# A change to a kernel

A Trainium2 kernel in raw Bass. Each change is traced through the code before it is run; then its result is given, and at the end why.

## The inputs

From the reference program:

~~~python
kernel_name = 'mk_gnn_ffn_d2_gnn_r8_3bb911'
~~~

The reference program's inputs, by name, type and shape:

~~~text
x: float32 [12500, 256]
src: int32 [212500]
dst: int32 [212500]
edge_weight: float32 [212500]
L0_gnn_W1: float32 [256, 64]
L0_gnn_b1: float32 [64]
L0_gnn_W2: float32 [64, 32]
L0_gnn_b2: float32 [32]
L0_gnn_Wd1: float32 [32, 64]
L0_gnn_bd1: float32 [64]
L0_gnn_Wd2: float32 [64, 256]
L0_gnn_bd2: float32 [256]
L0_ffn_sW1: float32 [256, 256]
L0_ffn_sb1: float32 [256]
L0_ffn_sW2: float32 [256, 128]
L0_ffn_sb2: float32 [128]
L0_ffn_sW3: float32 [128, 256]
L0_ffn_sb3: float32 [256]
L0_ffn_eW1: float32 [4, 256, 128]
L0_ffn_eb1: float32 [4, 128]
L0_ffn_eW2: float32 [4, 128, 64]
L0_ffn_eb2: float32 [4, 64]
L0_ffn_eW3: float32 [4, 64, 256]
L0_ffn_eb3: float32 [4, 256]
L0_ffn_gW: float32 [256, 4]
L0_ffn_gb: float32 [4]
L1_gnn_W: float32 [256, 256]
L1_gnn_attn_l: float32 [8, 32]
L1_gnn_attn_r: float32 [8, 32]
L1_ffn_attention_mask: float32 [8, 1, 1, 512]
L1_ffn_wr: float32 [256, 1]
L1_ffn_br: float32 [1]
L1_ffn_w1: float32 [256, 1024]
L1_ffn_b1: float32 [1024]
L1_ffn_w2: float32 [1024, 256]
L1_ffn_b2: float32 [256]
~~~

## The kernel

This version passes the check below. Parts that the changes do not touch are left out, as marked.

~~~python
import numpy as np
import concourse.bass as bass
from concourse import mybir
from contextlib import ExitStack
F32, BF16, I32 = mybir.dt.float32, mybir.dt.bfloat16, mybir.dt.int32
ALU, ACT, AX = mybir.AluOpType, mybir.ActivationFunctionType, mybir.AxisListType
P = 128
N, D = 12500, 256
E = 212500
TILES = -(-E // P)
TB = -(-TILES // P)
GW = 4
# ... lines 13 to 16 left out
SECT = 8
UNROLL = 4 * SECT
BLOCKS = -(-(TILES + WIN - 1) // UNROLL)
STEPS = BLOCKS * UNROLL
QUAD = 4
WBITS = 7
assert W <= 1 << WBITS
SB = -(-STEPS // P)
SP = SB * P
assert (STEPS - 1) - (TILES - 1) < W
# ... lines 27 to 35 left out
class Own:
    def __init__(self, eng, sem):
        self.eng, self.sem, self.base, self.k = eng, sem, 0, 0
# ... lines 39 to 41 left out
    def wait(self, back=0):
        self.eng.wait_ge(self.sem, self.base + self.k - back)
# ... lines 44 to 48 left out
    def turn(self, start, it, per):
        self.base, self.k = start + it * per, 0
    def finish(self, start, times, per):
        assert self.k == per, (self.k, per)
        self.base, self.k = start + times * per, 0
def over_groups(eng, body):
    with eng.Fori(0, GROUPS // 2) as gg:
# ... lines 56 to 103 left out
def schedule(nc, K, src, dst, ew):
    with Phase(nc, "sch") as ph:
# ... lines 106 to 120 left out
        shifted = ph.sb("shifted", [1, SP // QUAD], I32)
# ... lines 122 to 129 left out
        tile_ready, gathered = ph.sem("tile_ready"), ph.sem("gathered")
# ... lines 131 to 159 left out
        def _(pool):
# ... lines 161 to 166 left out
            for i in range(SB):
                pool.indirect_dma_start(out=se[:, i, :], out_offset=None, in_=K.etd,
                                        in_offset=bass.IndirectOffsetOnAxis(ap=tcol[:, i:i + 1], axis=0)
                                        ).then_inc(gathered, 16)
        @block.vector
        def _(dve):
# ... lines 173 to 191 left out
            own.did(dve.tensor_scalar(nwin[:, :], K.wcol[:, :], float(-P), None, ALU.mult))
# ... lines 193 to 197 left out
            quads = wrow[0:1, :].rearrange("a (q i) -> a q i", i=QUAD)
            own.then(dve.tensor_copy(K.wpack[0:1, :], quads[:, :, 0]))
            for i in range(1, QUAD):
                own.then(dve.tensor_scalar(shifted[0:1, :], quads[:, :, i], WBITS * i, None, ALU.logical_shift_left))
                own.then(dve.tensor_tensor(K.wpack[0:1, :], K.wpack[0:1, :], shifted[0:1, :], ALU.bitwise_or))
            dve.wait_ge(gathered, 16 * SB)
# ... lines 204 to 208 left out
            own.then(dve.tensor_tensor(key[:, :, :], key[:, :, :], val[:, :, :], ALU.mult))
            own.then(dve.tensor_scalar(val[:, :, :], se[:, :, P:2 * P], float(P), None, ALU.is_lt))
            dve.tensor_tensor(key[:, :, :], key[:, :, :], val[:, :, :], ALU.mult).then_inc(key_ready, 1)
# ... lines 212 to 234 left out
        def _(act):
            for i in range(SB):
                act.wait_ge(tp_done, i + 1)
                src_t = tp[i % 3][:, :].rearrange("p (a s) -> p a s", a=3)
                act.activation(K.edges[:, :, i * P:(i + 1) * P], src_t[:, 0:2, :], ACT.Copy)
                act.activation(K.ew[:, i * P:(i + 1) * P], src_t[:, 2, :], ACT.Copy).then_inc(tp_free, 1)
def degrees(nc, K):
    U, NB = UNROLL // 2, 2 * BLOCKS
    with Phase(nc, "deg") as ph:
# ... lines 244 to 263 left out
        def _(dve):
# ... lines 265 to 272 left out
            with dve.Fori(0, NB) as b:
# ... lines 274 to 283 left out
            dve.wait_ge(part_free, NB + 2)
# ... lines 285 to 292 left out
            dve.tensor_tensor(K.dis[:, :], deg[:, :], pos_[:, :], ALU.mult)
        @block.tensor
        def _(pe):
# ... lines 296 to 298 left out
            with pe.Fori(0, NB // 2) as bb:
# ... lines 300 to 320 left out
        def _(act):
            with act.Fori(0, NB // 2) as bb:
                for h in range(2):
                    b = bb * 2 + h
                    act.wait_ge(sel_free, b * U + 2 * U)
                    act.activation(parts[:, ds(b * U, U), :],
                                   pd[h][:, :].rearrange("p (s c) -> p s c", c=3), ACT.Copy).then_inc(part_free, 1)
            for i in range(SB):
                act.wait_ge(turned, i + 1)
                act.activation(partT[:, i, :], pt[i % 2][:, :], ACT.Copy).then_inc(turn_kept, 1)
            act.wait_ge(safe, 1)
            act.activation(deg[:, :], deg[:, :], ACT.Sqrt).then_inc(rooted, 1)
def gate(eng, token):
    eng.sem_inc(token, 1)
# ... lines 335 to 343 left out
def rstd_of(nc, K):
    with Phase(nc, f"rstd{nc.next_id()}") as ph:
# ... lines 346 to 348 left out
        def _(act):
            act.wait_ge(eps_ready, 1)
            act.activation(K.rs[:, :], K.mv[:, :, 1], ACT.Sqrt, bias=eps[:, 0:1]).then_inc(rooted, 1)
        @block.vector
        def _(dve):
# ... lines 354 to 357 left out
            own.then(dve.tensor_tensor(K.nmr[:, :], K.mv[:, :, 0], K.rs[:, :], ALU.mult))
            dve.tensor_scalar(K.nmr[:, :], K.nmr[:, :], -1.0, None, ALU.mult)
# ... lines 360 to 387 left out
def normal(act, K, xn, g, done):
    for i in range(GW):
        w = g * GW + i
        ins = act.activation(xn[:, i, :], K.x[:, ds(w, 1), :].rearrange("p a c -> p (a c)"), ACT.Identity,
                             bias=K.nmr[:, ds(w, 1)], scale=K.rs[:, ds(w, 1)])
# ... lines 393 to 398 left out
def first_table(nc, K, w1):
    with Phase(nc, "t1") as ph:
# ... lines 401 to 405 left out
        loaded, normed, turned, kept, mm_done, scaled, stored = (
            ph.sem(x) for x in ("loaded", "normed", "turned", "kept", "mm_done", "scaled", "stored"))
# ... lines 408 to 411 left out
            def body(g, h):
                act.wait_ge(turned, g + 1)
                normal(act, K, xn[h], g, normed)
            over_groups(act, body)
        @block.tensor
        def _(pe):
# ... lines 418 to 420 left out
            def body(g, h):
                pe.wait_ge(normed, g + 1)
                pe.wait_ge(kept, g + 1)
                turn_rows(nc, K, xn[h], px[h], turned)
                pe.wait_ge(kept, g + 3)
                pe.wait_ge(scaled, g + 1)
                for i in range(GW):
                    for k in range(2):
                        ins = nc.tensor.matmul(pm[h][:, i, :], xt[h][:, k, i * P:(i + 1) * P], wt[:, k, :],
                                               start=(k == 0), stop=(k == 1))
                ins.then_inc(mm_done, 1)
            over_groups(pe, body)
        @block.vector
        def _(dve):
            def body(g, h):
                dve.wait_ge(turned, g + 3)
                dve.tensor_copy(xt[h][:, :, :], px[h][:, :, :]).then_inc(kept, 1)
                dve.wait_ge(mm_done, g + 1)
                for i in range(GW):
                    w = g * GW + i
                    ins = dve.tensor_scalar(K.acc1[:, ds(w, 1), :].rearrange("p a c -> p (a c)"), pm[h][:, i, :],
                                            K.dis[:, ds(w, 1)], None, ALU.mult)
                ins.then_inc(scaled, 1)
# ... lines 444 to 450 left out
def take_indices(nc, K, act, idx, slots_used, idx_ready, column):
    with act.Fori(0, BLOCKS) as b:
        for j in range(UNROLL // SECT):
            act.wait_ge(slots_used, b * UNROLL + (j + 1) * SECT)
            act.activation(idx[:, j * SECT:(j + 1) * SECT], column(b, j), ACT.Copy).then_inc(idx_ready, 1)
def gather_rows(pool, table, idx, dest, idx_ready, taken, gathered):
    with pool.Fori(0, BLOCKS) as b:
        for j in range(UNROLL // SECT):
            pool.wait_ge(idx_ready, b * (UNROLL // SECT) + j + 1)
            pool.sem_inc(taken, 1)
            for k in range(j * SECT, (j + 1) * SECT):
                pool.indirect_dma_start(out=dest(k), out_offset=None, in_=table,
                                        in_offset=bass.IndirectOffsetOnAxis(ap=idx[:, k:k + 1], axis=0)
                                        ).then_inc(gathered[k], 16)
def unpack(nc, word):
    return [nc.s_assert_within((word >> (WBITS * i)) & ((1 << WBITS) - 1), 0, W - 1,
                               skip_runtime_bounds_check_because="a step less a tile is a window")
            for i in range(QUAD)]
def quad_windows(eng, K, quad):
    return unpack(eng.bass, eng.value_load(K.wpack[0:1, ds(quad, 1)]))
def graph_sum(nc, K, name, table, acc, C):
    RING = 4
    with Phase(nc, name) as ph:
        idx = ph.sb("idx", [P, UNROLL], I32)
        rows = ph.sb("rows", [P, UNROLL, C])
        sel = ph.sb("sel", [P, RING * QUAD, P])
        pm = [ph.ps(f"pm{i}", [P, QUAD, C]) for i in range(RING)]
        gathered = [ph.sem(f"gathered{k}") for k in range(UNROLL)]
        idx_ready, taken, sel_ready, mm_done, added = (
            ph.sem(x) for x in ("idx_ready", "taken", "sel_ready", "mm_done", "added"))
        block = ph.block()
        @block.scalar
        def _(act):
            take_indices(nc, K, act, idx, mm_done, idx_ready,
                         lambda b, j: K.edges[:, 0, ds(b * UNROLL + j * SECT, SECT)])
        @block.gpsimd
        def _(pool):
            gather_rows(pool, table, idx, lambda k: rows[:, k, :], idx_ready, taken, gathered)
        @block.vector
        def _(dve):
            def select(q, first):
                for i in range(QUAD):
                    s = first + i
                    ins = dve.tensor_scalar(sel[:, q * QUAD + i, :], K.iota[:, :], K.edges[:, 1, ds(s, 1)],
                                            K.ew[:, ds(s, 1)], ALU.is_equal, ALU.mult)
# ... lines 496 to 498 left out
            with dve.Fori(0, BLOCKS) as b:
                for q in range(UNROLL // QUAD):
                    s = b * UNROLL + q * QUAD
                    ws = quad_windows(dve, K, b * (UNROLL // QUAD) + q)
                    select((q + 1) % RING, s + QUAD)
                    dve.wait_ge(mm_done, UNROLL + s + QUAD)
                    for i in range(QUAD):
# ... lines 506 to 509 left out
        def _(pe):
            pe.sem_inc(mm_done, UNROLL)
            with pe.Fori(0, BLOCKS) as b:
                for q in range(UNROLL // QUAD):
                    pe.wait_ge(sel_ready, b * (UNROLL // QUAD) + q + 1)
                    for i in range(QUAD):
                        k = q * QUAD + i
                        pe.wait_ge(gathered[k], b * 16 + 16)
                        ins = nc.tensor.matmul(pm[q % RING][:, i, :], sel[:, (q % RING) * QUAD + i, :],
                                               rows[:, k, :], start=True, stop=True)
                    ins.then_inc(mm_done, QUAD)
def row_bias(sp, tile, bias, sem):
    sp.dma_start(tile, bias.unsqueeze(0).to_broadcast([P, bias.shape[0]])).then_inc(sem, 16)
def scaled_sums(dve, K, u, acc, bias, g):
    for i in range(GW):
        w = g * GW + i
        ins = dve.scalar_tensor_tensor(out=u[:, i, :], in0=acc[:, ds(w, 1), :].rearrange("p a c -> p (a c)"),
                                       scalar=K.dis[:, ds(w, 1)], in1=bias, op0=ALU.mult, op1=ALU.add)
    return ins
def second_table(nc, K, b1, w2):
    with Phase(nc, "t2") as ph:
# ... lines 531 to 536 left out
        loaded, summed, relued, turned, kept, mm_done, scaled, stored, passed = (
            ph.sem(x) for x in ("loaded", "summed", "relued", "turned", "kept", "mm_done", "scaled", "stored",
# ... lines 539 to 541 left out
        def _(dve):
# ... lines 543 to 545 left out
            def body(g, h):
                if not (isinstance(g, int) and g == GROUPS - 1):
                    dve.wait_ge(relued, g + 2)
                    scaled_sums(dve, K, u[1 - h], K.acc1, bt[:, :], g + 1).then_inc(summed, 1)
                dve.wait_ge(mm_done, g + 3)
                for i in range(GW):
                    w = g * GW + i
                    ins = dve.tensor_scalar(K.acc2[:, ds(w, 1), :].rearrange("p a c -> p (a c)"), pm[h][:, i, :],
                                            K.dis[:, ds(w, 1)], None, ALU.mult)
                ins.then_inc(scaled, 1)
            over_groups(dve, body)
        @block.scalar
        def _(act):
            act.sem_inc(turned, 2)
            act.sem_inc(mm_done, 2)
            act.sem_inc(relued, 1)
            def body(g, h):
                act.wait_ge(summed, g + 1)
                act.wait_ge(turned, g + 1)
                act.activation(v[h][:, :, :], u[h][:, :, :], ACT.Relu).then_inc(relued, 1)
                act.wait_ge(turned, g + 3)
                act.wait_ge(mm_done, g + 1)
                act.activation(ht[h][:, :], pt[h][:, :], ACT.Copy).then_inc(kept, 1)
            over_groups(act, body)
        @block.tensor
        def _(pe):
            pe.wait_ge(loaded, 32)
            def body(g, h):
                pe.wait_ge(relued, g + 2)
                gate(pe, passed)
                for i in range(GW):
                    ins = nc.tensor.transpose(pt[h][:, i * P:(i + 1) * P], v[h][:, i, :], K.ident[:, :])
                ins.then_inc(turned, 1)
                pe.wait_ge(kept, g + 1)
                pe.wait_ge(scaled, g + 1)
                for i in range(GW):
                    ins = nc.tensor.matmul(pm[h][:, i, :], ht[h][:, i * P:(i + 1) * P], wt[:, :], start=True, stop=True)
                ins.then_inc(mm_done, 1)
# ... lines 584 to 591 left out
def decode(nc, K, b2, wd1, bd1, wd2, bd2):
    with Phase(nc, "dec") as ph:
# ... lines 594 to 617 left out
        def _(dve):
# ... lines 619 to 623 left out
            def body(g, h):
                own.turn(start, g, 2 * GW + 2)
                if not (isinstance(g, int) and g == GROUPS - 1):
                    dve.wait_ge(relued, g + 2)
                    scaled_sums(dve, K, u[1 - h], K.acc2, bt[:, :], g + 1).then_inc(summed, 1)
                dve.wait_ge(sig_done, g + 1)
                xg = K.x[:, ds(g * GW, GW), :]
                ins = dve.tensor_tensor(xg, xg, sg[h][:, :, :], ALU.add)
                own.then(ins)
                dve.sem_inc(used, 1)
                stats_of(dve, own, K, st, xg, g * GW, GW, passed)
            over_groups(dve, body)
        @block.scalar
        def _(act):
# ... lines 638 to 641 left out
            def body(g, h):
                act.wait_ge(summed, g + 1)
                act.activation(v[h][:, :, :], u[h][:, :, :], ACT.Relu).then_inc(relued, 1)
                act.wait_ge(turned, g + 1)
                act.activation(zt[:, :], pt[:, :], ACT.Copy).then_inc(z_kept, 1)
                act.wait_ge(d_done, g + 1)
                act.activation(dt[0:CH1, :], pd[:, :], ACT.Relu, bias=b1t[:, 0:1]).then_inc(d_kept, 1)
                act.wait_ge(o_done, g + 1)
                act.wait_ge(used, g + 1)
                act.activation(sg[h][:, :, :], po[h][:, :, :], ACT.Sigmoid).then_inc(sig_done, 1)
# ... lines 652 to 655 left out
            def body(g, h):
                pe.wait_ge(relued, g + 2)
                gate(pe, passed)
                for i in range(GW):
                    ins = nc.tensor.transpose(pt[:, i * P:(i + 1) * P], v[h][:, i, :], K.ident[:, :])
                ins.then_inc(turned, 1)
                pe.wait_ge(z_kept, g + 1)
                nc.tensor.matmul(pd[:, :], w1t[:, :], zt[:, :], start=True, stop=True).then_inc(d_done, 1)
                pe.wait_ge(d_kept, g + 1)
                for i in range(GW):
                    ins = nc.tensor.matmul(po[h][:, i, :], dt[:, i * P:(i + 1) * P], w2t[:, :], start=True, stop=True)
                ins.then_inc(o_done, 1)
# ... lines 668 to 670 left out
def mixture(nc, K, a):
    NE, EH1, EH2, SH1, SH2 = 4, 128, 64, 256, 128
    PAIRS = NE * EH2 // P
    with Phase(nc, "moe") as ph:
# ... lines 675 to 704 left out
        S = {x: ph.sem(x) for x in names}
# ... lines 706 to 796 left out
        def _(act):
# ... lines 798 to 801 left out
            def body(g, h):
# ... lines 803 to 808 left out
                act.activation(lg[:, :, :], at(0)[:, 0:GW * NE].rearrange("p (w e) -> p w e", e=NE), ACT.Copy
                               ).then_inc(S["lg_kept"], 1)
                for m in range(2 + NE):
                    act.wait_ge(S["ring_done"], g * FFN_RING + 2 + m)
                    bias = sb1[:, m:m + 1] if m < 2 else eb1[:, m - 2:m - 1]
                    if m == 0:
                        act.wait_ge(S["e2_done"], g + 1)
                    act.activation(h1[:, m, :], at(1 + m)[:, :], ACT.Relu, bias=bias).then_inc(S["h1_kept"], 1)
# ... lines 817 to 820 left out
                act.activation(h2[:, :], at(7)[:, :], ACT.Relu, bias=sb2[:, 0:1]).then_inc(S["h2_kept"], 1)
# ... lines 822 to 824 left out
                act.activation(g5t[:, :], at(8)[0:NE + 1, :], ACT.Copy).then_inc(S["g5t_kept"], 1)
# ... lines 826 to 829 left out
        def _(dve):
# ... lines 831 to 842 left out
            def columns(g, h):
                dve.wait_ge(S["turned"], g + 1)
                dve.tensor_copy(xt[h][:, :, :], px[:, :, :]).then_inc(S["xt_kept"], 1)
            columns(0, 0)
            def body(g, h):
                own.turn(start, g, 18 + 2 * GW + 1)
# ... lines 849 to 856 left out
                own.then(tt(gt[:, :, :], ex[:, :, :], over(sm[:, :]), ALU.mult))
# ... lines 858 to 862 left out
                own.then(tt(eqx[:, :, :, :], eqx[:, :, :, :], low[:, :, :].unsqueeze(1).to_broadcast(X5), ALU.mult))
# ... lines 864 to 867 left out
                own.then(dve.scalar_tensor_tensor(out=gt[:, :, :], in0=rank[:, :, :], scalar=1.5, in1=ex[:, :, :],
                                                  op0=ALU.is_lt, op1=ALU.mult))
# ... lines 870 to 872 left out
                own.then(tt(g5[:, :, 0:NE], gt[:, :, :], over(sm[:, :]), ALU.mult))
                dve.sem_inc(S["weighed"], 1)
                if not last(g):
                    columns(g + 1, 1 - h)
                dve.wait_ge(S["e2_done"], g + 2)
                dve.wait_ge(S["e2t_kept"], g + 1)
                dve.tensor_tensor(e2[:, :, :].rearrange("p w (e c) -> p w e c", c=EH2),
                                  pe2[:, :, :].rearrange("p w (e c) -> p w e c", c=EH2),
                                  g5[:, :, 0:NE].unsqueeze(3).to_broadcast([P, GW, NE, EH2]),
                                  ALU.mult).then_inc(S["e2_ready"], 1)
# ... lines 883 to 889 left out
def project(nc, K, w, al, ar):
    with Phase(nc, "proj") as ph:
# ... lines 892 to 900 left out
        loaded, normed, turned, kept, mm_done, f_kept, chain, w_ready, a2_kept, spilled = (
            ph.sem(x) for x in ("loaded", "normed", "turned", "kept", "mm_done", "f_kept", "chain", "w_ready",
# ... lines 903 to 914 left out
            def body(g, h):
                sp.wait_ge(f_kept, g + 2)
                rows = slice_rows(g)
                sp.dma_start(K.ftd[rows, :].rearrange("(w p) c -> p w c", p=P), ft[h][:, :, 0:RW]).then_inc(stored[h], 16)
# ... lines 919 to 923 left out
        def _(act):
            act.sem_inc(turned, 2)
            act.sem_inc(f_kept, 1)
            def body(g, h):
                act.wait_ge(turned, g + 1)
                normal(act, K, xn[h], g, normed)
                act.wait_ge(mm_done, g + 2)
                act.wait_ge(stored[h], (g - h) * 8 + 16)
                act.wait_ge(a2_kept, g + 1)
                heads = ft[h][:, :, 0:HEADS * H1].rearrange("p w (h d) -> p w h d", d=H1)
                act.activation(heads[:, :, :, 0:HD], pf[:, :, 0:D].rearrange("p w (h d) -> p w h d", d=HD), ACT.Copy)
                act.activation(ft[h][:, :, HEADS * H1:RW + HEADS], pf[:, :, D:WC], ACT.Copy).then_inc(f_kept, 1)
            over_groups(act, body)
        @block.tensor
        def _(pe):
            pe.wait_ge(w_ready, 1)
            pe.sem_inc(kept, 2)
            pe.sem_inc(mm_done, 1)
            def body(g, h):
                pe.wait_ge(normed, g + 1)
                pe.wait_ge(kept, g + 1)
                turn_rows(nc, K, xn[h], px[h], turned)
                pe.wait_ge(kept, g + 3)
                pe.wait_ge(f_kept, g + 1)
                for i in range(GW):
                    for k in range(2):
                        ins = nc.tensor.matmul(pf[:, i, 0:WC], xt[h][:, k, i * P:(i + 1) * P], wt[:, k, :],
                                               start=(k == 0), stop=(k == 1))
                ins.then_inc(mm_done, 1)
            over_groups(pe, body)
        @block.vector
        def _(dve):
            own = Own(dve, chain)
            dve.wait_ge(loaded, 48)
            for i in range(2):
                own.then(dve.tensor_tensor(pr[:, :, :], wt[:, :, 0:D], at[:, i, :].unsqueeze(1).to_broadcast([P, 2, D]),
                                           ALU.mult))
# ... lines 961 to 966 left out
            def body(g, h):
                dve.wait_ge(turned, g + 3)
                dve.wait_ge(mm_done, g + 1)
                dve.tensor_copy(xt[h][:, :, :], px[h][:, :, :]).then_inc(kept, 1)
                dve.wait_ge(f_kept, g + 2)
                dve.tensor_copy(K.a2[:, ds(g * GW, GW), :], ft[h][:, :, RW:RW + HEADS]).then_inc(a2_kept, 1)
# ... lines 973 to 975 left out
def segment_flags(nc, K):
    with Phase(nc, "flag") as ph:
# ... lines 978 to 994 left out
            sp.wait_ge(stored, 48)
        @block.vector
        def _(dve):
            own = Own(dve, chain)
            own.did(dve.memset(flb[:, :, :], 0.0))
            dve.wait_ge(loaded, 48)
            own.then(dve.tensor_tensor(fl[:, :, :], ks[:, :, 1:P + 2], ks[:, :, 0:P + 1], ALU.not_equal))
            own.then(dve.tensor_scalar(fl[:, :, :], fl[:, :, :], NEG, None, ALU.mult))
            own.did(dve.tensor_copy(flb[:, :, 0:P + 1], fl[:, :, :]))
            for i in range(2):
                own.did(dve.tensor_reduce(th[:, i, :], fl[:, :, i:i + P], AX.X, ALU.min))
            own.wait()
            dve.sem_inc(made, 1)
# ... lines 1008 to 1019 stand in the diff
        sel = ph.sb("sel", [P, SEGS, P])
        bc = ph.sb("bc", [P, SEGS, P], BF16)
        sel_t = ph.sb("sel_t", [P, SEGS, P], BF16)
        a2b = ph.sb("a2b", [P, W, PARTS, HEADS], BF16)
        other = ph.sb("other", [P, PERIOD])
        a1 = ph.sb("a1", [P, SEGS, HEADS])
        a2 = ph.sb("a2", [P, P])
        fl = ph.sb("fl", [P, P + 2], BF16)
        mx, my = ph.sb("mx", [P, P]), ph.sb("my", [P, P])
        th = ph.sb("th", [1, 2, HEADS, SLOT])
        rv = ph.sb("rv", [1, 2, HEADS * SLOT + 1])
        ro = ph.sb("ro", [1, 2, HEADS * SLOT + 1])
        rc = ph.sb("rc", [1, 2, SEGS, HEADS])
# ... lines 1033 to 1036 left out
        pm = [ph.ps(f"pm{i}", [P, 512]) for i in range(QUAD)]
        pwi = ph.ps("pwi", [P, 2, P])
        pw, count = pwi[:, 0, :], pwi[:, 1, :]
        pxr = ph.ps("pxr", [P, 3, P])
        px, pr = pxr[:, 0, :], pxr[0:1, 1:3, :]
        pma = ph.ps("pma", [P, 4, P])
        pmx, pa = pma[:, 0, :], pma[:, 1:4, :].rearrange("p a b -> p (a b)")
        pcf = ph.ps("pcf", [P, 2 + HEADS])
        pc, pf = pcf[:, 0:2], pcf[:, 2:2 + HEADS]
        gathered = [ph.sem(f"gathered{k}") for k in range(SECTS)]
        (idx_ready, taken, sel_ready, weighed, mm_done, added, bc_loaded, apart, t_ready, o_ready, a_done, a1_ready,
         x_turned, fl_loaded, th_loaded, local_done, row_done, row_kept, row_scanned, carry_kept, col_done, m_ready,
         m_turned, d_ready, p_ready, f_done, chain, passed, set_up, split, counted, c_kept, a2_kept) = (
            ph.sem(x) for x in (
                "idx_ready taken sel_ready weighed mm_done added bc_loaded apart t_ready o_ready a_done a1_ready "
                "x_turned fl_loaded th_loaded local_done row_done row_kept row_scanned carry_kept col_done m_ready "
# ... lines 1053 to 1066 stand in the diff
                sp.dma_start(bc[:, :, :].rearrange("p s e -> p (s e)"),
                             K.reld[ds(n * (SEGS * P), SEGS * P)].unsqueeze(0).to_broadcast([P, SEGS * P])
                             ).then_inc(bc_loaded, 16)
            def flags(n):
                sp.dma_start(fl[:, :], K.fld[ds(n * SEGS, SEGS), :].unsqueeze(1).to_broadcast([SEGS, HEADS, P + 2])
                             ).then_inc(fl_loaded, 16)
                for d in range(2):
                    sp.dma_start(th[0:1, d, :, 1 - d:SLOT - d],
                                 K.thd[d:d + 1, ds(n * SEGS, SEGS)].unsqueeze(1).to_broadcast([1, HEADS, SEGS])
                                 ).then_inc(th_loaded, 16)
            places(0)
            sp.wait_ge(set_up, 1)
            flags(0)
            sp.wait_ge(t_ready, 1)
            places(1)
# ... lines 1082 to 1084 left out
            places(2)
            def body(turn, i, more, most):
                b = block_of(turn, i)
                if most:
                    sp.wait_ge(m_ready, b + 2)
                    flags(b + 2)
                    if not isinstance(b, int) or b + 3 < NB:
                        sp.wait_ge(t_ready, b + 3)
                        places(b + 3)
            blocks(sp, body)
        @block.gpsimd
        def _(pool):
            def section(turn, j):
                pool.wait_ge(idx_ready, turn * SECTS + j + 1)
                pool.sem_inc(taken, 1)
                for k in range(j * SECT, (j + 1) * SECT):
                    pool.indirect_dma_start(out=rows[:, k, :], out_offset=None, in_=K.ftd,
                                            in_offset=bass.IndirectOffsetOnAxis(ap=idx[:, k:k + 1], axis=0)
                                            ).then_inc(gathered[j], 16)
            with pool.Fori(0, STEPS // SLOTS) as turn:
                for j in range(SECTS):
                    section(turn, j)
            for j in range(STEPS % SLOTS // SECT):
                section(STEPS // SLOTS, j)
        @block.scalar
        def _(act):
            def take(section, j):
# ... lines 1112 to 1120 stand in the diff
            def distances(n):
                act.wait_ge(bc_loaded, n * 16 + 16)
                act.activation(sel_t[:, :, :], bc[:, :, :], ACT.Abs, bias=K.ncol[:, 0:1]).then_inc(apart, 1)
            def columns(n, i):
                act.wait_ge(apart, n + 1)
# ... lines 1126 to 1132 stand in the diff
                    ins = act.activation(
                        rv[0:1, d, 0:HEADS * SLOT].rearrange("a (h s) -> a s h", s=SLOT)[:, 1 - d:SLOT - d, :],
                        pr[:, d, :].rearrange("a (s h) -> a s h", h=HEADS), ACT.Copy)
                ins.then_inc(row_kept, 1)
            def carries(n):
                act.wait_ge(row_scanned, n + 1)
                act.activation(rc[:, :, :, :],
                               ro[0:1, :, 1:HEADS * SLOT + 1].rearrange("a d (h s) -> a d s h", s=SLOT)[:, :, 0:SEGS, :],
                               ACT.Copy).then_inc(carry_kept, 1)
            def weights(n):
                act.wait_ge(d_ready, n + 1)
                act.activation(pe_row[:, :], df[0:1, P:P + HEADS], ACT.Exp)
                act.activation(pw, df[:, 0:P], ACT.Exp).then_inc(p_ready, 1)
            act.activation(count, K.iota[:, :], ACT.Copy).then_inc(counted, 1)
            for j in range(SECTS):
                take(j, j)
            distances(0)
            columns(0, 0)
            attention_of(0, 0)
            ends(0)
            carries(0)
            weights(0)
            act.wait_ge(a_done, 1)
            distances(1)
            columns(1, 1)
            attention_of(0, 1)
            ends(1)
            carries(1)
            def body(turn, i, more, most):
                b = block_of(turn, i)
                n, m = b + 1, b + 2
# ... lines 1164 to 1170 stand in the diff
                    act.wait_ge(a_done, n + 1)
# ... lines 1172 to 1179 stand in the diff
                    carries(m)
            blocks(act, body)
        @block.tensor
        def _(pe):
            mm, turn_ = nc.tensor.matmul, nc.tensor.transpose
            def heads_turned(n):
                pe.wait_ge(a1_ready, n + 1)
                turn_(px, a1[:, :, :].rearrange("p s h -> p (s h)"), K.ident[:, :]).then_inc(x_turned, 1)
            def own_places(n, q):
                at = [a2b[:, ds(w, 1), :, :].rearrange("p a c h -> p (a c h)")
                      for w in quad_windows(pe, K, n * NQ + q)]
                for a in at:
                    pe.lower_ap(a)
                return at
            def own_attention(n, at):
# ... lines 1195 to 1197 left out
                for s in range(SEGS):
                    ins = mm(pa[:, s * PARTS * HEADS:(s + 1) * PARTS * HEADS], sel_t[:, s, :], at[s], start=True,
# ... lines 1200 to 1214 left out
            def factor(n):
                pe.wait_ge(p_ready, n + 1)
                pe.wait_ge(sel_ready, n * NQ + 1)
                mm(pf, sel[0:1, 0, :], pe_row[:, :], start=True, stop=True).then_inc(f_done, 1)
            def sums(b, i, q, k0=0, k1=QUAD):
                if k0 == 0:
                    pe.wait_ge(weighed, b * NQ + q + 1)
                    pe.wait_ge(sel_ready, b * NQ + q + 1)
                for k in range(k0, k1):
                    s = q * QUAD + k
                    pe.wait_ge(added, b * SEGS + s + 1)
                    mm(pm[k][:, 0:WIDTH], sel[:, s, :], rows[:, slot(i, s), 0:WIDTH],
                       start=True, stop=True).then_inc(mm_done, 1)
            pe.wait_ge(split, 1)
            for n in range(2):
                heads_turned(n)
                ends_turned(n)
                own_attention(n, [a for q in range(NQ) for a in own_places(n, q)])
# ... lines 1233 to 1235 left out
            def body(turn, i, more, most):
                b = block_of(turn, i)
# ... lines 1238 to 1240 left out
                if more:
                    pe.wait_ge(c_kept, b + 2)
                factor(b)
                if more:
                    maxima_turned(n)
                sums(b, i, 0, 2, QUAD)
# ... lines 1247 to 1258 left out
                sums(b, i, 3, 2, QUAD)
# ... lines 1260 to 1264 left out
        def _(dve):
# ... lines 1266 to 1271 left out
            dve.sem_inc(added, QUAD)
            for c in range(PARTS):
                own.then(dve.tensor_copy(a2b[:, :, c, :], K.a2[:, :, :]))
                if c < PARTS - 1:
# ... lines 1276 to 1279 left out
            def hots(n, q):
                s, at = n * SEGS + q * QUAD, q * QUAD
                tt(sel[:, at:at + QUAD, :], count.unsqueeze(1).to_broadcast([P, QUAD, P]),
                   K.edges[:, 1, ds(s, QUAD)].unsqueeze(2).to_broadcast([P, QUAD, P]), ALU.is_equal
                   ).then_inc(sel_ready, 1)
# ... lines 1285 to 1290 left out
            def along(n):
# ... lines 1292 to 1301 left out
                own.did(dve.tensor_copy(by_head(rv[0:1, 0, 0:width])[:, :, 0], by_head(ro[0:1, 0, 1:width + 1])[:, :, SEGS]))
            def joined(n):
                dve.wait_ge(a_done, n + 1)
                own.then(dve.tensor_reduce(a2[:, :].rearrange("p (s h) -> p s h", h=HEADS),
                                           pa.rearrange("p (s c h) -> p s h c", c=PARTS, h=HEADS), AX.X, ALU.add))
# ... lines 1307 to 1314 left out
            def exponents(n):
# ... lines 1316 to 1325 left out
                own.then(dve.scalar_tensor_tensor(out=uv[:, :, :], in0=uv[:, :, :], scalar=0.2, in1=uv[:, :, :],
                                                  op0=ALU.mult, op1=ALU.max))
                tt(df[:, :], uv[:, 0, :], uv[:, 1, :], ALU.subtract).then_inc(d_ready, 1)
            def weigh(b, i, q):
                if q == 0:
                    dve.wait_ge(p_ready, b + 1)
                s0 = slot(i, q * QUAD)
                r = rows[:, s0:s0 + QUAD, 0:WIDTH].rearrange("p s (h d) -> p s h d", d=H1)
                p = pw[:, q * QUAD * HEADS:(q + 1) * QUAD * HEADS].rearrange("p (s h) -> p s h", h=HEADS)
                tt(r, r, p.unsqueeze(3).to_broadcast([P, QUAD, HEADS, H1]), ALU.mult).then_inc(weighed, 1)
            flat_acc = K.acc[:, :, :, :].rearrange("p w h d -> p (w h d)")
            def places(b, q):
                ws = quad_windows(dve, K, b * NQ + q)
                at = [flat_acc[:, ds(w * WIDTH, WIDTH)] for w in ws]
                counts = [b * SEGS + (q * QUAD + QUAD + k) for k in range(QUAD)]
                for a in at:
                    dve.lower_ap(a)
                for c in counts:
                    dve.compute_val(c)
                return at, counts
            def rescale(b, i, where):
                at, order = where
                a = at[0].rearrange("p (h d) -> p h d", d=H1)
                dve.wait_ge(o_ready, b + 1)
# ... lines 1350 to 1374 stand in the diff
            joined(1)
            crossing(1)
# ... lines 1377 to 1420 stand in the diff
    with Phase(nc, "elu") as ph:
        xg = [ph.sb(f"xg{i}", [P, GW, D]) for i in range(2)]
        o = ph.sb("o", [P, GW, D])
        m = ph.sb("m", [P, GW, D])
        e = ph.sb("e", [P, GW, D])
        den = ph.sb("den", [P, GW, HEADS])
        st = ph.sb("st", [P, GW, 8])
        loaded = [ph.sem(f"loaded{i}") for i in range(2)]
        chain, low_ready, exped, used, passed = (ph.sem(x) for x in ("chain", "low_ready", "exped", "used", "passed"))
        block = ph.block()
        @block.sync
        def _(sp):
            sp.sem_inc(used, 2)
            def body(g, h):
                sp.wait_ge(used, g + 1)
                sp.dma_start(xg[h][:, :, :], K.xd[slice_rows(g), :].rearrange("(w p) c -> p w c", p=P)
                             ).then_inc(loaded[h], 16)
            over_groups(sp, body)
        @block.vector
        def _(dve):
            own = Own(dve, chain)
            def body(g, h):
                own.turn(0, g, 5 + 2 * GW + 1)
                a = K.acc[:, ds(g * GW, GW), :, :]
                heads = o[:, :, :].rearrange("p w (h d) -> p w h d", d=HD)
                x = K.x[:, ds(g * GW, GW), :]
                own.then(dve.tensor_scalar(den[:, :, :], a[:, :, :, HD], 0.5, None, ALU.max))
                own.then(dve.reciprocal(den[:, :, :], den[:, :, :]))
                own.then(dve.tensor_tensor(heads, a[:, :, :, 0:HD], den[:, :, :].unsqueeze(3).to_broadcast([P, GW, HEADS, HD]),
                                           ALU.mult))
                dve.tensor_scalar(m[:, :, :], o[:, :, :], 0.0, None, ALU.min).then_inc(low_ready, 1)
                dve.wait_ge(exped, g + 1)
                own.then(dve.scalar_tensor_tensor(out=o[:, :, :], in0=o[:, :, :], scalar=0.0, in1=e[:, :, :], op0=ALU.max, op1=ALU.add))
                dve.wait_ge(loaded[h], (g - h) * 8 + 16)
                own.then(dve.scalar_tensor_tensor(out=x, in0=o[:, :, :], scalar=-1.0, in1=xg[h][:, :, :], op0=ALU.add,
                                                  op1=ALU.add))
                dve.sem_inc(used, 1)
                stats_of(dve, own, K, st, x, g * GW, GW, passed)
# ... lines 1459 to 1461 left out
            def body(g, h):
                act.wait_ge(low_ready, g + 1)
                act.activation(e[:, :, :], m[:, :, :], ACT.Exp).then_inc(exped, 1)
            over_groups(act, body)
    rstd_of(nc, K)
def choose(nc, K, wr, br):
    BITS = 16
    with Phase(nc, "top") as ph:
# ... lines 1470 to 1497 left out
            def body(g, h):
                act.wait_ge(read, g + 1)
                normal(act, K, xn[h], g, normed)
# ... lines 1501 to 1511 left out
        def _(dve):
# ... lines 1513 to 1516 left out
            def body(g, h):
                own.turn(start, g, GW + 1)
                dve.wait_ge(normed, g + 1)
                for i in range(GW):
                    own.did(dve.scalar_tensor_tensor(out=junk[:, i, :], in0=xn[h][:, i, :], scalar=1.0, in1=wrt[:, :],
                                                     op0=ALU.mult, op1=ALU.mult, accum_out=dots[:, i:i + 1]))
                own.wait()
                dve.sem_inc(read, 1)
                own.then(ts(wv[:, ds(g * GW, GW)], dots[:, :], brt[:, 0:1], None, ALU.add))
# ... lines 1526 to 1534 left out
            own.then(tt(up[:, :], up[:, :], K.real[:, :], ALU.mult))
# ... lines 1536 to 1540 left out
            def search(r, of, wanted):
                own.then(dve.memset(cur[:, :], 0.0))
                for b in reversed(range(BITS)):
# ... lines 1544 to 1547 left out
                    own.then(ts(step[:, :], ptot[:, :], wanted, float(1 << b), ALU.is_ge, ALU.mult))
                    own.then(tt(cur[:, :], cur[:, :], step[:, :], ALU.add))
                return r
            def left_over(r):
                own.then(dve.tensor_reduce(cnt[:, :], sure[:, :], AX.X, ALU.add))
                ask(r)
                own.then(ts(left[:, :], ptot[:, :], -1.0, float(TOP), ALU.mult, ALU.add))
# ... lines 1555 to 1559 left out
            own.then(tt(low[:, :], low[:, :], tie[:, :], ALU.mult))
# ... lines 1561 to 1565 left out
            assert r == COUNTS
# ... lines 1567 to 1569 left out
            own.then(dve.tensor_tensor_scan(rank[:, :], ones[:, :], hit[:, :], 0.0, ALU.mult, ALU.add))
# ... lines 1571 to 1573 left out
            own.then(tt(tie[:, :], tie[:, :], rank[:, :], ALU.mult))
            own.then(tt(sure[:, :], sure[:, :], tie[:, :], ALU.add))
            dve.tensor_tensor(K.sw[:, :], wv[:, :], sure[:, :], ALU.mult)
def feed_forward(nc, K, w1, b1, w2, b2, out):
# ... lines 1578 to 1580 left out
    with Phase(nc, "ffn") as ph:
# ... lines 1582 to 1589 left out
        py = ph.ps("py", [P, GW, D])
# ... lines 1591 to 1596 left out
        def _(sp):
# ... lines 1598 to 1603 left out
            with sp.Fori(0, GROUPS // 2) as gg:
# ... lines 1605 to 1619 left out
        def _(act):
# ... lines 1621 to 1623 left out
            def body(g, h):
                if not last(g):
                    act.wait_ge(y_used, g + 1)
                    normal(act, K, xn[1 - h], g + 1, normed)
                for m in range(M):
                    act.wait_ge(h_done, g * M + m + 1)
                    act.activation(h1[:, m, :], ring[m % RING][:, :], ACT.Gelu_apprx_tanh, bias=b1t[:, m:m + 1]
                                   ).then_inc(h_kept, 1)
# ... lines 1632 to 1637 left out
            def body(g, h):
                pe.wait_ge(xt_kept, g + 1)
                for m in range(M):
                    pe.wait_ge(h_kept, g * M + m + 1)
                    for k in range(2):
                        ins = nc.tensor.matmul(ring[m % RING][:, :], w1t[:, k, m * P:(m + 1) * P], xt[h][:, k, :],
                                               start=(k == 0), stop=(k == 1))
                    ins.then_inc(h_done, 1)
                if not last(g):
                    pe.wait_ge(normed, g + 2)
                    turn_rows(nc, K, xn[1 - h], px, turned)
                pe.wait_ge(y_used, g + 1)
                pe.wait_ge(h_kept, g * M + RING + M)
                for i in range(GW):
                    nc.tensor.matmul(py[:, i, :], K.ones[0:1, :], b2t[:, :], start=True, stop=False)
                    for m in range(M):
                        ins = nc.tensor.matmul(py[:, i, :], h1[:, m, i * P:(i + 1) * P], w2t[:, m, :],
                                               start=False, stop=(m == M - 1))
                ins.then_inc(y_done, 1)
            over_groups(pe, body)
        @block.vector
        def _(dve):
            own = Own(dve, chain)
            def columns(g, h):
                dve.wait_ge(turned, g + 1)
                dve.tensor_copy(xt[h][:, :, :], px[:, :, :]).then_inc(xt_kept, 1)
            dve.sem_inc(y_used, 1)
            columns(0, 0)
            def body(g, h):
                own.turn(0, g, GW)
                if not last(g):
                    columns(g + 1, 1 - h)
                dve.wait_ge(y_done, g + 1)
                dve.wait_ge(stored[h], (g - h) * 8 + 16)
                for i in range(GW):
                    own.did(dve.scalar_tensor_tensor(out=y[h][:, i, :], in0=py[:, i, :],
                                                     scalar=K.sw[:, ds(g * GW + i, 1)], in1=xn[h][:, i, :],
                                                     op0=ALU.mult, op1=ALU.add))
                own.wait()
                dve.sem_inc(y_used, 1)
                dve.tensor_tensor(y[h][:, :, :], y[h][:, :, :], K.x[:, ds(g * GW, GW), :], ALU.add
                                  ).then_inc(y_ready, 1)
# ... lines 1680 to 1682 left out
def build(nc, a, out, until=None, dump=None):
    K = Kept()
    with ExitStack() as stack:
# ... lines 1686 to 1698 left out
        K.reld = dram("places", [SP * P], BF16)
# ... lines 1700 to 1705 left out
        K.wpack = sb("wpack", [1, SP // QUAD], I32)
# ... lines 1707 to 1760 left out
~~~

## The check

Each version is built for the chip and then run in the instruction-level simulator with its race detector on. The run must end, and the outputs must be finite and agree with the reference within bounds. A version can fail by a data race, a semaphore race, a deadlock, NaN or inf, wrong values, a read of memory that it has not written, or a refusal by the build. The simulator fills memory that was never written with NaN and refuses most reads of bytes that still belong to an earlier tile.

## Change 1, to the kernel above

~~~diff
--- before.py
+++ after.py
@@ -1008,12 +1008,12 @@
 def attention(nc, K):
     SEGS, SECTS = P // HEADS, 6
     NB, NQ, SLOTS = STEPS // SEGS, SEGS // QUAD, SECTS * SECT
-    PERIOD, PARTS = 3, 3
+    PERIOD, PARTS, LONG = 3, 3, 9
     H1 = HD + 1
     SLOT = SEGS + 1
     WIDTH = HEADS * H1
-    TURNS = NB // PERIOD
-    assert PERIOD * SEGS == SLOTS and SEGS == 2 * SECT and (NB % PERIOD) * 2 < SECTS
+    TURNS = (NB - 3) // LONG
+    assert PERIOD * SEGS == SLOTS and SEGS == 2 * SECT and LONG % PERIOD == 0 and TURNS * LONG + 2 < NB
     with Phase(nc, "att") as ph:
         idx = ph.sb("idx", [P, SLOTS], I32)
         rows = ph.sb("rows", [P, SLOTS, RW])
@@ -1053,14 +1053,13 @@
                 "m_turned d_ready p_ready f_done chain passed set_up split counted c_kept a2_kept").split())
         block = ph.block()
         def blocks(eng, body):
-            with eng.Fori(0, TURNS - 1) as turn:
-                for i in range(PERIOD):
+            with eng.Fori(0, TURNS) as turn:
+                for i in range(LONG):
                     body(turn, i, True, True)
-            for b in range((TURNS - 1) * PERIOD, NB):
-                body(b // PERIOD, b % PERIOD, b < NB - 1, b < NB - 2)
-        block_of = lambda turn, i: turn * PERIOD + i
-        following = lambda turn, i, by: (turn + (i + by) // PERIOD, (i + by) % PERIOD)
-        slot = lambda i, s: i * SEGS + s
+            for b in range(TURNS * LONG, NB):
+                body(b // LONG, b % LONG, b < NB - 1, b < NB - 2)
+        block_of = lambda turn, i: turn * LONG + i
+        slot = lambda i, s: i % PERIOD * SEGS + s
         @block.sync
         def _(sp):
             def places(n):
@@ -1112,9 +1111,10 @@
                 act.activation(idx[:, j * SECT:(j + 1) * SECT], K.edges[:, 0, ds(section * SECT, SECT)], ACT.Copy
                                ).then_inc(idx_ready, 1)
             def attention_of(turn, i):
+                use, third = divmod(i, PERIOD)
                 for k in range(2):
-                    j = 2 * i + k
-                    act.wait_ge(gathered[j], turn * (SECT * 16) + SECT * 16)
+                    j = 2 * third + k
+                    act.wait_ge(gathered[j], turn * (LONG // PERIOD * SECT * 16) + (use + 1) * SECT * 16)
                     ins = act.activation(a1[:, k * SECT:(k + 1) * SECT, :],
                                          rows[:, j * SECT:(j + 1) * SECT, HEADS * H1:RW], ACT.Copy)
                 ins.then_inc(a1_ready, 1)
@@ -1126,7 +1126,7 @@
                 act.activation(sel_t[:, :, :], sel_t[:, :, :], ACT.Relu, bias=K.ones[:, 0:1], scale=-1.0
                                ).then_inc(t_ready, 1)
                 act.wait_ge(t_ready, n + 1)
-                act.activation(other[:, i:i + 1], sel_t[:, 0, 0:1], ACT.Copy, bias=1.0, scale=-1.0).then_inc(o_ready, 1)
+                act.activation(other[:, i % PERIOD:i % PERIOD + 1], sel_t[:, 0, 0:1], ACT.Copy, bias=1.0, scale=-1.0).then_inc(o_ready, 1)
             def ends(n):
                 act.wait_ge(row_done, n + 1)
                 for d in range(2):
@@ -1164,7 +1164,7 @@
                 def refill(k):
                     act.wait_ge(mm_done, b * SEGS + (k + 1) * SECT)
                     if not isinstance(turn, int) or 2 * b + k + SECTS < STEPS // SECT:
-                        take(b * 2 + (k + SECTS), 2 * i + k)
+                        take(b * 2 + (k + SECTS), (2 * i + k) % SECTS)
                 if more:
                     weights(n)
                 if most:
@@ -1172,8 +1172,8 @@
                     distances(m)
                 refill(0)
                 if most:
-                    columns(m, (i + 2) % PERIOD)
-                    attention_of(*following(turn, i, 2))
+                    columns(m, i + 2)
+                    attention_of(turn, i + 2)
                     ends(m)
                 refill(1)
                 if most:
@@ -1350,25 +1350,26 @@
                 dve.wait_ge(f_done, b + 1)
                 dve.wait_ge(added, order[0])
                 own.then(dve.scalar_tensor_tensor(out=a, in0=pf.unsqueeze(2).to_broadcast([P, HEADS, H1]),
-                                                  scalar=other[:, i:i + 1], in1=a, op0=ALU.add, op1=ALU.mult))
+                                                  scalar=other[:, i % PERIOD:i % PERIOD + 1], in1=a, op0=ALU.add, op1=ALU.mult))
             def add(b, q, where, k0=0, k1=QUAD):
                 at, order = where
                 for k in range(k0, k1):
                     dve.wait_ge(added, order[k])
-                    dve.wait_ge(mm_done, order[k] - (QUAD - 1))
+                    if k % 2 == 0:
+                        dve.wait_ge(mm_done, order[k] - (QUAD - 2))
                     tt(at[k], at[k], pm[k][:, 0:WIDTH], ALU.add).then_inc(added, 1)
             AHEAD = 1 + 3 + 1 + 1
             PER = AHEAD + 1 + 6 + 1
             own.did(dve.memset(K.acc[:, :, :, :], 0.0))
-            for q in range(NQ):
-                hots(0, q)
+            hots(0, 0)
+            hots(0, 1)
             local(0)
             along(0)
             joined(0)
             crossing(0)
             whole(0)
             exponents(0)
-            for q in range(NQ):
+            for q in range(NQ - 1):
                 weigh(0, 0, q)
             local(1)
             along(1)
@@ -1377,44 +1378,44 @@
             start = own.start()
             def body(turn, i, more, most):
                 b = block_of(turn, i)
-                n, m, ni = b + 1, b + 2, (i + 1) % PERIOD
+                n, m = b + 1, b + 2
                 own.turn(start, b, PER)
                 if not more:
                     own.base -= AHEAD
+                weigh(b, i, 3)
+                where = places(b, 0)
                 if more:
                     whole(n)
-                where = places(b, 0)
                 rescale(b, i, where)
                 add(b, 0, where, 0, 2)
+                hots(b, 2)
+                hots(b, 3)
                 if more:
                     exponents(n)
                 add(b, 0, where, 2, QUAD)
-                if more:
-                    weigh(n, ni, 0)
                 where = places(b, 1)
                 add(b, 1, where)
                 if more:
-                    weigh(n, ni, 1)
+                    weigh(n, i + 1, 0)
+                where = places(b, 2)
+                if more:
                     hots(n, 0)
-                where = places(b, 2)
                 add(b, 2, where)
                 if most:
                     local(m)
                 if more:
-                    weigh(n, ni, 2)
-                    hots(n, 1)
+                    weigh(n, i + 1, 1)
+                where = places(b, 3)
                 if most:
                     along(m)
-                where = places(b, 3)
                 add(b, 3, where)
-                if more:
-                    weigh(n, ni, 3)
-                    hots(n, 2)
-                    hots(n, 3)
                 if most:
                     joined(m)
                     crossing(m)
                     assert own.k == PER
+                if more:
+                    weigh(n, i + 1, 2)
+                    hots(n, 1)
             blocks(dve, body)
 def attended(nc, K):
     K.x = K.acc[:, :, :, :].rearrange("p w h d -> p w (h d)")[:, :, 0:D]
~~~

### Trace

1. The hunks in order.
 - Constants: LONG = 9, TURNS = (NB-3)//LONG, and a new assert.
 - `blocks`, `block_of` and `slot`: nine blocks per hardware trip; `following` goes.
 - `attention_of`: the wait values on `gathered[j]`.
 - `columns`, `rescale`: the `other` column becomes `i % PERIOD`.
 - `refill`: the `idx` section becomes `(2 * i + k) % SECTS`.
 - ACT body: `i + 2` is passed directly.
 - `add`: waits on `mm_done` only for even k, one higher.
 - DVE prologue: two `hots`, three `weigh`.
 - DVE body: `weigh`, `hots` and `places` move (buffers `rows`, `sel`, PSUM `pwi`; semaphores `weighed`, `sel_ready`).

2. Sizes. TILES = 1661. The definitions of WIN and W are left out. About 98 windows gives BLOCKS = 55 and STEPS = 1760. `SEGS == 2 * SECT` gives SEGS 16, HEADS 8, NB 110, NQ 4, SLOTS 48. TURNS = 107//9 = 11, the loop covers blocks 0..98, and the assert reads 101 < 110. The tail runs 99..109. Block 107 is turn 11, i 8; block 109 is turn 12, i 1, with both flags false. In the last loop trip, block 98 touches block 101 at most. Coverage is complete.

3. Do the rings still line up? 9 is a multiple of 3, so b mod 3 equals i mod 3, and `slot` and `other` agree for writer and reader. For i = 8, `weigh(n, i + 1, q)` gives slot third 0, and b+1 = 9(turn+1) is also third 0. The refill section 2b+k+6 modulo 6 equals (2i+k) mod 6, since 18·turn vanishes. Pool's section order (36 turns of 6, then 4) is unchanged and matches.

4. `gathered[j]` values. Block m uses its third for the (m//3 + 1)-th time, each use adding 8·16 = 128. The code waits for turn·384 + (use+1)·128. At turn 0, i = 0, block 2: use 0, j = 4,5, value 128. In a middle trip, turn 5, i = 8, block 55: i+2 = 10, use 3, third 1, value 1920+512 = 2432, and (55//3+1)·128 = 19·128 = 2432. Last, block 109 from turn 11, i 8: 4224+512 = 4736. Sections with j = 2,3 get 37 uses, 37·128 = 4736. The wait is for the full count each time, which the Trainium skill's DMA page requires for "all data landed".

5. `add`. order[k] = 16b+4q+4+k. For k = 0 the wait is 16b+4q+2, so matmuls k = 0 and 1 are both complete; for k = 2 it is 16b+4q+4, covering 2 and 3. Reads of `pm[1]` and `pm[3]` are thereby covered. Can the higher wait lock PE? Matmul s waits for `added` ≥ 16b+s+1, with 4 pre-added, so matmul k of quad q needs only the add k of quad q-1. At b = 0, s = 3 needs 4, already there; s = 5 needs 6, which is add 1 of quad 0, and that add needs mm_done 2. The printed splits of `sums` fall at 2, matching `add(b, 0, where, 0, 2)`. No cycle. The wait on `added` before every add stays, so repeated windows remain ordered.

6. `weighed` and `sel_ready` counts. Prologue: `weigh` 0,1,2 gives 3; the body begins with `weigh(b, i, 3)`, giving 4b+4, then n's 0,1,2. `hots`: prologue 2, body b's 2 and 3, then n's 0 and 1. Both keep quad order, so 4b+q+1 still names the right event. At block 109 nothing of n is issued.

7. Is `sel` overwritten early? `hots(b, 2)` and `hots(b, 3)` follow `add(b-1, 3)`, whose k = 2 wait covers mm_done 16b, every matmul of block b-1. `hots(n, 0)` follows `add(b, 1)` and also rescale's `f_done` wait, so `factor(b)` has finished with sel[0:1,0]. `hots(n, 1)` follows `add(b, 3)`. Closed by those waits.

8. PSUM bank `pwi` holds both `pw` and `count`. The PSUM page says two engines in one bank and quadrant at once collide, so each DVE touch must stay clear of ACT's Exp into `pw`. ACT writes between `d_ready` n+1 (end of `exponents(n)`) and `p_ready` n+1. `weigh(b, i, 3)`, `hots(b, 2)` and `hots(b, 3)` come before `exponents(n)`, whose chained `own.then` instructions and final increment follow them. After it come only adds on `pm` until `weigh(n, i + 1, 0)` waits on `p_ready` n+1, and only then `hots(n, 0)`. The prologue is alike: `hots(0, 0)` and `hots(0, 1)` precede `exponents(0)`. The same argument keeps the old `pw` alive for the deferred quad 3. `pe_row` is safe too, since rescale (with its `f_done` wait) precedes `exponents`.

9. Later publishing, as a deadlock question. PE starts block b with quad 0: weighed 4b+1 and sel_ready 4b+1 are issued in body b-1. Factor needs `c_kept` b+2; its increment is unseen, but `whole(n)` still precedes the rescale that waits on `f_done`. DVE reaches `hots(b, 2)` after needing only factor and matmuls 0 and 1. `maxima_turned(n)` precedes PE's second half of quad 0, with no need for quad 2. ACT's `refill(1)` needs mm_done 16b+16: quad 3 was weighed at the body's top and selected before `exponents(n)`. `along(m)` needs `ends(m)`, which on ACT precedes `refill(1)`. `joined(m)` needs `a_done`; the PE work of body b needs no weigh or hots of n. The left-out PE lines are not otherwise checkable.

10. The chain count. `weigh`, `hots` and `places` make no visible use of `own`. PER = 6+8 = 14 and the relative order of whole, rescale, exponents, local, along, joined, crossing is unchanged. Block 108 does 8 of 14, and block 109 subtracts AHEAD = 6. Agreed.

11. `rows` reuse: the deferred `weigh(b, i, 3)` precedes PE's quad 3 by `weighed`, PE's `mm_done` gates `refill(1)`, and that gates pool's gather through `idx_ready`. Ordered. The deferred weigh runs after the `p_ready` b+1 wait issued in body b-1, so its rows have arrived.

12. Registers: `places(b, 0)` now stays live over `whole` and two `hots`, and the loop body is three times longer. Nothing printed gives a limit that this exceeds; it is the remaining uncertainty.

13. Weighing: no count, slot or ordering fails. The riskiest access is `hots`/`weigh` on bank `pwi` beside ACT's Exp; it is closed by `d_ready` before and `dve.wait_ge(p_ready, b + 1)` after. The forecast is a pass, with some doubt for left-out lines and register use.

Verdict before the run: it passes the check (chance of passing: 84 in 100).

### Result

The version passed the check. It also gave the right result on a Trainium2 chip.

## Why change 1 passed

A near version failed with a data race:

~~~text
PsumBankConflict: PSUM bank conflict (core 0): DVE READ(att_pwi) and the earlier Activation WRITE(att_pwi) both use PSUM bank 4, partitions 0-31, and nothing orders them: the earlier instruction is Activation instruction #1423 and engine DVE is only synchronized with Activation instructions through #1421.
Prior Instruction I-7307 : ACT Activation out=[dt.float32@att_pwi_set:[[256, 128], [1, 128]]] in=[dt.float32@att_df_set:[[136, 128], [1, 128]], 0, 1, 0] func=ActivationFunctionType.Exp  update:S[att_p_ready]++1
[cut]
~~~

From that version to this one:

~~~diff
--- before.py
+++ after.py
@@ -1390,8 +1390,8 @@
                 add(b, 0, where, 0, 2)
                 hots(b, 2)
+                hots(b, 3)
                 if more:
                     exponents(n)
                 add(b, 0, where, 2, QUAD)
-                hots(b, 3)
                 where = places(b, 1)
                 add(b, 1, where)
~~~

The easiest break is PSUM tensor `pwi`. It holds `pw`, which ACT rewrites with Exp, and `count`, which every `hots` reads on DVE. The PSUM skill page states the rule: two engines may not access one bank and quadrant at once, even at different columns.

ACT writes `pw` in `weights(n)` after `act.wait_ge(d_ready, n + 1)`. The increment that opens this window is the last instruction of `exponents(n)`. DVE closes it with `dve.wait_ge(p_ready, b + 1)` at q == 0, inside `weigh(n, i + 1, 0)`.

Here `weigh(b, i, 3)`, `hots(b, 2)` and `hots(b, 3)` all stand before `exponents(n)`, and `hots(n, 0)` and `hots(n, 1)` stand after the `p_ready` wait. Between the two points the printed lines leave only adds on `pm` and address work.

The near version had `hots(b, 3)` after `add(b, 0, where, 2, QUAD)`, inside the window. Its message names I-7307, the ACT Exp that updates `att_p_ready`, against an unordered DVE READ of `att_pwi`. That read is likely the `count` operand of `hots(b, 3)`, since the move of that line is the whole difference between the versions.

The trace in hindsight. The forecast was right. Step 8 decided it: it found the shared bank and both ends of the window, and placed every `hots` outside it.

Step 9 has one false phrase: "needing only factor and matmuls 0 and 1". DVE must also pass `whole(n)`, which comes first and whose lines are left out, and the printed `dve.wait_ge(o_ready, b + 1)` in `rescale`, which waits on ACT. The step's no-deadlock finding leaned partly on such lines, as did the "about 98 windows" estimate in step 2.

The recounts hold: 2432 for block 55, 4736 for block 109, `mm_done` 16b before `hots(b, 2)`, and PER 14 with 6 subtracted at block 109.

The simulator and chip results settle the doubts of steps 9 and 12 for this program: no deadlock, and the build accepted the register use.

To carry over. When a change moves reads of a PSUM tensor that shares its bank with another engine's output, find the increment that lets that engine write and the wait that shows it done. Check that each moved read stands outside that stretch, even when it touches other columns.
